# A change to a kernel

A Trainium2 kernel in Tile for eight cores. Each change is traced through the code before it is run; then its result is given, and at the end why.

## The reference

~~~python
import numpy as np
import jax
import jax.numpy as jnp
def _softmax(x, axis=-1):
    return jax.nn.softmax(x, axis=axis)
def _gelu(x):
    return jax.nn.gelu(x, approximate=True)
def _silu(x):
    return jax.nn.silu(x)
def _sigmoid(x):
    return jax.nn.sigmoid(x)
def _layernorm(x, axis=-1, eps=1e-05):
    m = jnp.mean(x, axis=axis, keepdims=True)
    v = jnp.var(x, axis=axis, keepdims=True)
    return (x - m) / jnp.sqrt(v + eps)
def _scatter_add(tgt, idx, src, axis=0):
    return tgt.at[idx].add(src)
def _segment_sum(src, seg, n):
    return jax.ops.segment_sum(src, seg, n)
kernel_name = 'mk_seq_preln_d1_jaxref_r8_dd3721'
def setup_float32(seed: int=0):
    np.random.seed(seed)
    _w = jnp.asarray
    def _L0_attn_setup():
        import jax, jax.numpy as jnp
        import numpy as np
        B, L, D_IN, D_OUT, H, WIN = (1, 256, 128, 128, 16, 64)
        D_H = D_OUT // H
        key = jax.random.key(0)
        ks = jax.random.split(key, 5)
        s = 0.02
        return {'x': jax.random.normal(ks[0], (B, L, D_IN), dtype=jnp.float32), 'Wq': jax.random.normal(ks[1], (D_IN, D_OUT), dtype=jnp.float32) * s, 'Wk': jax.random.normal(ks[2], (D_IN, D_OUT), dtype=jnp.float32) * s, 'Wv': jax.random.normal(ks[3], (D_IN, D_OUT), dtype=jnp.float32) * s, 'Wo': jax.random.normal(ks[4], (D_OUT, D_IN), dtype=jnp.float32) * s}
    _L0_attn_in = _L0_attn_setup()
    def _L0_ffn_setup():
        import jax, jax.numpy as jnp
        import numpy as np
        TOP_K = 2
        CAPACITY_FACTOR = 1.0
        key = jax.random.key(0)
        ks = jax.random.split(key, 4)
        sl, bs, hs, ffn, E = (256, 8, 128, 512, 8)
        x = jax.random.normal(ks[0], (sl, bs, hs), dtype=jnp.float32)
        w_router = jax.random.normal(ks[1], (hs, E), dtype=jnp.float32) * 0.02
        w1 = jax.random.normal(ks[2], (E, hs, ffn), dtype=jnp.float32) * 0.02
        w2 = jax.random.normal(ks[3], (E, ffn, hs), dtype=jnp.float32) * 0.02
        bias = jnp.zeros((1, 1, hs), dtype=jnp.float32)
        return {'x': x, 'w_router': w_router, 'w1': w1, 'w2': w2, 'bias': bias}
    _L0_ffn_in = _L0_ffn_setup()
    _d = {'L0_attn_x': _L0_attn_in['x'], 'L0_attn_Wq': _L0_attn_in['Wq'], 'L0_attn_Wk': _L0_attn_in['Wk'], 'L0_attn_Wv': _L0_attn_in['Wv'], 'L0_attn_Wo': _L0_attn_in['Wo'], 'L0_ffn_w_router': _L0_ffn_in['w_router'], 'L0_ffn_w1': _L0_ffn_in['w1'], 'L0_ffn_w2': _L0_ffn_in['w2'], 'L0_ffn_bias': _L0_ffn_in['bias']}
    _x0 = _d['L0_attn_x']
    _d['L0_attn_x'] = jax.random.normal(jax.random.fold_in(jax.random.key(0), 1), (8, 1024, 128), dtype=_x0.dtype)
    del _x0
    return _d
def reference_float32(L0_attn_x, L0_attn_Wq, L0_attn_Wk, L0_attn_Wv, L0_attn_Wo, L0_ffn_w_router, L0_ffn_w1, L0_ffn_w2, L0_ffn_bias):
    def _L0_attn_ref(x, Wq, Wk, Wv, Wo):
        import jax, jax.numpy as jnp
        import numpy as np
        B, L, D_IN, D_OUT, H, WIN = (1, 256, 128, 128, 16, 64)
        D_H = D_OUT // H
        Bx, Lx, _ = x.shape
        W = min(WIN, Lx)
        scale = D_H ** (-0.5)
        def split_heads(t):
            return t.reshape(Bx, Lx, H, D_H).transpose(0, 2, 1, 3)
        q = split_heads(x @ Wq)
        k = split_heads(x @ Wk)
        v = split_heads(x @ Wv)
        offsets = jnp.arange(W) - (W - 1)
        idx = jnp.arange(Lx)[:, None] + offsets[None, :]
        invalid = idx < 0
        idx = jnp.clip(idx, 0, Lx - 1)
        k_win = jnp.take(k, idx, axis=2)
        v_win = jnp.take(v, idx, axis=2)
        scores = jnp.einsum('bhld,bhlwd->bhlw', q, k_win) * scale
        scores = jnp.where(invalid[None, None, :, :], -jnp.inf, scores)
        attn = jax.nn.softmax(scores, axis=-1)
        ctx = jnp.einsum('bhlw,bhlwd->bhld', attn, v_win)
        ctx = ctx.transpose(0, 2, 1, 3).reshape(Bx, Lx, D_OUT)
        return ctx @ Wo
    def _L0_ffn_ref(x, w_router, w1, w2, bias):
        import jax, jax.numpy as jnp
        import numpy as np
        TOP_K = 2
        CAPACITY_FACTOR = 1.0
        sl, bs, hs = x.shape
        E = w_router.shape[1]
        xf = x.reshape(-1, hs)
        T = xf.shape[0]
        capacity = int(CAPACITY_FACTOR * TOP_K * T / E)
        scores = jax.nn.softmax(xf @ w_router, axis=-1)
        expert_weights, top_experts = jax.lax.top_k(scores, TOP_K)
        flat_e = top_experts.reshape(-1)
        flat_w = expert_weights.reshape(-1)
        N = flat_e.shape[0]
        order = jnp.argsort(flat_e, stable=True)
        bin_ids = flat_e[order]
        tpe = jnp.zeros((E,), jnp.int32).at[flat_e].add(1)
        starts = jnp.cumsum(tpe) - tpe
        offsets = jnp.arange(N) - starts[bin_ids]
        valid = offsets < capacity
        slot = jnp.where(valid, bin_ids * capacity + offsets, E * capacity)
        src = order // TOP_K
        xb = jnp.zeros((E * capacity + 1, hs), x.dtype).at[slot].set(xf[src])
        xb = xb[:-1].reshape(E, capacity, hs)
        h = jax.nn.gelu(jnp.einsum('ech,ehf->ecf', xb, w1))
        y = jnp.einsum('ecf,efh->ech', h, w2).reshape(E * capacity, hs)
        yv = jnp.where(valid[:, None], y[jnp.minimum(slot, E * capacity - 1)], 0.0)
        out = jnp.zeros((T, hs), x.dtype).at[src].add(flat_w[order][:, None] * yv)
        return out.reshape(sl, bs, hs) + bias
    x = L0_attn_x
    x = x + _L0_attn_ref(_layernorm(x, axis=-1), L0_attn_Wq, L0_attn_Wk, L0_attn_Wv, L0_attn_Wo)
    x = x + _L0_ffn_ref(_layernorm(x, axis=-1), L0_ffn_w_router, L0_ffn_w1, L0_ffn_w2, L0_ffn_bias)
    return x
_drawn_inputs = setup_float32
def setup_float32(seed=0):
    import zlib
    import numpy as np
    out = dict(_drawn_inputs(seed))
    spreads = {'L0_ffn_bias': (0.0, 0.1)}
    factors = {'L0_attn_Wq': 8.0,
     'L0_attn_Wk': 8.0,
     'L0_attn_Wv': 8.0,
     'L0_attn_Wo': 7.971,
     'L0_ffn_w_router': 5.303,
     'L0_ffn_w1': 4.756,
     'L0_ffn_w2': 4.689}
    for name, (base, spread) in spreads.items():
        noise = np.random.default_rng([zlib.crc32(name.encode()), seed]).standard_normal(out[name].shape)
        drawn = base * np.exp(spread * noise) if base else spread * noise
        out[name] = jnp.asarray(drawn.astype(out[name].dtype))
    for name, factor in factors.items():
        out[name] = (out[name] * factor).astype(out[name].dtype)
    return out
def setup_inputs():
    return {k: jnp.asarray(v).astype(jnp.bfloat16) for k, v in setup_float32(0).items()}
def reference(**inputs):
    out = reference_float32(**{k: v.astype(jnp.float32) for k, v in inputs.items()})
    return jax.tree.map(lambda v: v.astype(jnp.bfloat16), out)
~~~

## The kernel

This version passes the check below.

~~~python
import ml_dtypes
import numpy as np
import concourse.bass as bass
from concourse import mybir
F32 = mybir.dt.float32
BF16 = mybir.dt.bfloat16
F16 = mybir.dt.float16
ALU = mybir.AluOpType
AF = mybir.ActivationFunctionType
AX = mybir.AxisListType
CORES = ("core_a", "core_b", "hbm")
SSCALE = 2.0**-16
def input_shard_spec():
    return {"L0_attn_x": (CORES, None, None)}
def _consts():
    p = np.arange(128)
    s = p // 32
    i = p % 32
    ident = np.eye(128)
    selT = (i[:, None] == i[None, :]).astype(np.float32)
    c = np.arange(96)
    age = c[None, :] - i[:, None]
    tri = np.where((age >= 0) & (age < 64), 0.0, -30000.0)
    tri4 = np.tile(tri, (1, 4))
    hm = np.repeat(((p // 8) % 4)[:, None] == np.arange(4)[None, :], 32, axis=1)
    vm = np.repeat(s[:, None] == np.arange(4)[None, :], 8, axis=1)
    ca = np.concatenate([ident, selT, tri4, hm, vm], 1).astype(np.float16)
    iota = np.tile((1000 + np.repeat(np.arange(64), 8))[None, :], (128, 1))
    lstrict = (p[:, None] < p[None, :]).astype(np.float32)
    cb = np.concatenate([lstrict, iota], 1).astype(np.float16)
    tb = np.tile(-1e-6 * np.arange(8), (128, 2))
    cf = tb.astype(np.float32)
    sones = (((np.arange(32) // 8)[None, :] == s[:, None]) * SSCALE).astype(ml_dtypes.bfloat16)
    lt = np.repeat((np.arange(8)[None, :] < np.arange(8)[:, None]), 8, axis=1)
    return ca, cb, cf, sones, lt.astype(np.float32)
def kernel(tc, ins, outs):
    nc = tc.nc
    x, out = ins["L0_attn_x"], outs[0]
    pid = nc.sync.partition_id()
    ca_d, cb_d, cf_d, so_d, lt_d = [nc.inline_tensor(a, name=f"cst{k}") for k, a in enumerate(_consts())]
    Q = range(4)
    with (
        tc.tile_pool(name="w", bufs=1) as wp,
        tc.tile_pool(name="act", bufs=1) as ap,
        tc.tile_pool(name="tmp", bufs=2) as tp,
        tc.tile_pool(name="psb", bufs=1, space=bass.MemoryType.PSUM) as pb,
        tc.tile_pool(name="psa", bufs=2, space=bass.MemoryType.PSUM) as pa,
        tc.tile_pool(name="pss", bufs=2, space=bass.MemoryType.PSUM) as pss,
    ):
        big = pb.tile([128, 4, 512], F32, name="big")
        turn = [0]
        def half():
            turn[0] ^= 1
            return turn[0]
        accb = lambda: pa.tile([128, 512], F32, name="accb")
        sm = lambda: pss.tile([128, 512], F32, name="sm")
        sm16 = lambda: pss.tile([128, 1024], F16, name="sm16", tag="sm")
        xv = x[0].rearrange("(q p c) d -> p q c d", q=4, c=2)
        xs = [ap.tile([128, 2, 128], BF16, name=f"xs{q}") for q in Q]
        ca = wp.tile([128, 800], F16, name="ca")
        cf = wp.tile([128, 16], F32, name="cf")
        cb = wp.tile([128, 640], F16, name="cb")
        sones = wp.tile([128, 32], BF16, name="sones")
        wqkv = [wp.tile([128, 128], BF16, name=f"wqkv{k}") for k in range(4)]
        wr = wp.tile([128, 8], BF16, name="wr")
        bias = wp.tile([128, 128], BF16, name="bias")
        lt = wp.tile([128, 64], F32, name="lt")
        w1 = wp.tile([128, 8, 512], BF16, name="w1")
        w2 = wp.tile([128, 8, 4, 128], BF16, name="w2")
        nc.sync.dma_start(out=xs[0][:], in_=xv[:, 0])
        nc.scalar.dma_start(out=ca[:, 0:128], in_=ca_d[:, 0:128])
        nc.sync.dma_start(out=xs[1][:], in_=xv[:, 1])
        nc.scalar.dma_start(out=wqkv[0][:], in_=ins["L0_attn_Wq"][:, :])
        nc.sync.dma_start(out=wqkv[1][:], in_=ins["L0_attn_Wk"][:, :])
        nc.scalar.preload_act_table_set("natural_log_exp_and_others")
        nc.sync.dma_start(out=wqkv[2][:], in_=ins["L0_attn_Wv"][:, :])
        nc.sync.dma_start(out=ca[:, 128:800], in_=ca_d[:, 128:800])
        nc.sync.dma_start(out=xs[2][:], in_=xv[:, 2])
        nc.sync.dma_start(out=xs[3][:], in_=xv[:, 3])
        nc.sync.dma_start(out=sones[:], in_=so_d[:, :])
        nc.sync.dma_start(out=wqkv[3][:], in_=ins["L0_attn_Wo"][:, :])
        nc.sync.dma_start(out=wr[:], in_=ins["L0_ffn_w_router"][:, :])
        nc.sync.dma_start(out=cf[:], in_=cf_d[:, :])
        nc.sync.dma_start(out=cb[:], in_=cb_d[:, :])
        nc.sync.dma_start(out=bias[:], in_=ins["L0_ffn_bias"][0].broadcast_to([128, 128]))
        nc.sync.dma_start(out=lt[:], in_=lt_d[bass.ds(pid, 1), :].broadcast_to([128, 64]))
        ident, selT, tri4 = ca[:, 0:128], ca[:, 128:256], ca[:, 256:640]
        hm = ca[:, 640:768].rearrange("p (s i) -> p s i", s=4)
        vm = ca[:, 768:800].rearrange("p (s d) -> p s d", s=4)
        lstrict, iota = cb[:, 0:128], cb[:, 128:640]
        ones = wp.tile([128, 128], F16, name="ones")
        mhalf = wp.tile([128, 2], F32, name="mhalf")
        nc.gpsimd.memset(mhalf[:], -0.5)
        zeros = wp.tile([128, 512], F16, name="zeros")
        eps = wp.tile([128, 1], F32, name="eps")
        nc.vector.memset(eps[:], 1e-5)
        nc.vector.memset(ones[:], 1.0)
        nc.vector.memset(zeros[:], 0.0)
        for e2 in range(2):
            es = slice(4 * e2, 4 * e2 + 4)
            nc.gpsimd.dma_start(out=w1[:, es], in_=ins["L0_ffn_w1"][es].rearrange("e h f -> h e f"))
        for e2 in range(2):
            es = slice(4 * e2, 4 * e2 + 4)
            nc.gpsimd.dma_start(out=w2[:, es], in_=ins["L0_ffn_w2"][es].rearrange("e (f c) h -> f e c h", c=4))
        def layernorm(src, dst, on_act):
            st = tp.tile([128, 2, 6], F32, name="st")
            mv = tp.tile([128, 2, 2], F32, name="mv")
            for c in range(2):
                nc.vector.bn_stats(out=st[:, c], in_=src[:, c])
                nc.vector.bn_aggr(out=mv[:, c], in_=st[:, c])
            rstd = tp.tile([128, 2], F32, name="rstd")
            if on_act:
                nc.scalar.activation(rstd[:], mv[:, :, 1], AF.Ln, bias=eps[:])
                nc.scalar.activation(rstd[:], rstd[:], AF.Exp, scale=-0.5)
            else:
                nc.gpsimd.tensor_scalar(out=rstd[:], in0=mv[:, :, 1], scalar1=1e-5, scalar2=None, op0=ALU.add)
                nc.gpsimd.tensor_tensor(out=rstd[:], in0=rstd[:], in1=mhalf[:], op=ALU.pow)
            for c in range(2):
                nc.vector.tensor_scalar(
                    out=dst[:, c], in0=src[:, c], scalar1=mv[:, c, 0:1], scalar2=rstd[:, c : c + 1],
                    op0=ALU.subtract, op1=ALU.mult,
                )
        qT = [ap.tile([128, 320], F16, name=f"qT{q}") for q in Q]
        kx = [ap.tile([128, 8, 4, 32], F16, name=f"kx{q}") for q in Q]
        vx = [ap.tile([128, 8, 4, 4, 8], F16, name=f"vx{q}") for q in Q]
        nc.gpsimd.memset(qT[3][:, 256:320], 0.0)
        def head(q):
            xn = tp.tile([128, 2, 128], F16, name="xn")
            layernorm(xs[q], xn, True)
            xt_ps = sm16()
            for c in range(2):
                nc.tensor.transpose(xt_ps[:, c * 128 : (c + 1) * 128], xn[:, c], ident)
            xnT = tp.tile([128, 256], F16, name="xnT")
            nc.vector.tensor_copy(
                out=xnT[:].rearrange("p (t c) -> p c t", c=2),
                in_=xt_ps[:, 0:256].rearrange("p (c t) -> p c t", c=2),
            )
            ps = sm()
            nc.tensor.matmul(ps[:, 0:256], wqkv[0][:], xnT[:], start=True, stop=True)
            nc.tensor.matmul(ps[:, 256:512], wqkv[1][:], xnT[:], start=True, stop=True)
            kT = tp.tile([128, 256], F16, name="kT")
            nc.scalar.copy(qT[q][:, 0:256], ps[:, 0:256])
            nc.scalar.copy(kT[:], ps[:, 256:512])
            if q:
                nc.gpsimd.tensor_copy(out=qT[q - 1][:, 256:320], in_=qT[q][:, 0:64])
            nc.vector.tensor_tensor(
                out=kx[q][:], in0=kT[:].rearrange("p (b i) -> p b i", i=32).unsqueeze(2).broadcast_to([128, 8, 4, 32]),
                in1=hm.unsqueeze(1).broadcast_to([128, 8, 4, 32]), op=ALU.mult,
            )
            ps = sm()
            for b in range(8):
                for s in range(4):
                    nc.tensor.matmul(
                        ps[32 * s : 32 * s + 32, 32 * b : 32 * b + 32], xnT[:, 32 * b : 32 * b + 32],
                        wqkv[2][:].rearrange("p (g s d) -> p g s d", g=4, s=4)[:, :, s], start=True, stop=True,
                    )
            vc = tp.tile([128, 8, 4, 8], F16, name="vc")
            nc.scalar.copy(vc[:].rearrange("p b g d -> p (b g d)"), ps[:, 0:256])
            sh = [128, 32, 4, 8]
            nc.vector.tensor_tensor(
                out=vx[q][:].rearrange("p b g s d -> p (b g) s d"),
                in0=vc[:].rearrange("p b g d -> p (b g) d").unsqueeze(2).broadcast_to(sh),
                in1=vm.unsqueeze(1).broadcast_to(sh), op=ALU.mult,
            )
        acc = [None] * 4
        def attn(q):
            for u in range(4):
                if q + u == 0:
                    acc[0] = accb()
                    nc.tensor.matmul(acc[0][:], zeros[:, 0:128], zeros[:], start=True, stop=False, skip_group_check=True)
                if u == 3 and q < 3:
                    acc[q + 1] = accb()
                    nc.tensor.matmul(
                        acc[q + 1][:], zeros[:, 0:128], zeros[:], start=True, stop=False, skip_group_check=True
                    )
                o = 256 * half()
                for g in range(4):
                    r = slice(32 * g, 32 * g + 32)
                    nc.tensor.matmul(
                        big[:, g, o : o + 192], selT[r], tri4[r, 0:192], start=True, stop=False, skip_group_check=True
                    )
                for j in range(2):
                    b = 2 * u + j
                    for g in range(4):
                        r = slice(32 * g, 32 * g + 32)
                        nc.tensor.matmul(
                            big[:, g, o + j * 96 : o + (j + 1) * 96], kx[q][r, b].rearrange("p s i -> p (s i)"),
                            qT[q][r, b * 32 : b * 32 + 96], start=False, stop=True, skip_group_check=True,
                        )
                P = tp.tile([128, 4, 192], BF16, name="P", bufs=6)
                nc.scalar.activation(P[:], big[:, :, o : o + 192], AF.Exp, scale=8.0**-0.5)
                for j in range(2):
                    b = 2 * u + j
                    gb = 8 * q + b
                    for qq in (q, q + 1):
                        lo, hi = max(32 * gb, 256 * qq), min(32 * gb + 96, 256 * qq + 256)
                        if lo >= hi or qq > 3:
                            continue
                        for k in range(2):
                            for g in range(4):
                                r = slice(32 * g, 32 * g + 32)
                                lhsT = vx[q][:, b, g].rearrange("p s d -> p (s d)") if k == 0 else sones[:]
                                oo = k * 256 - 256 * qq
                                nc.tensor.matmul(
                                    acc[qq][r, lo + oo : hi + oo], lhsT,
                                    P[:, g, j * 96 + lo - 32 * gb : j * 96 + hi - 32 * gb],
                                    start=False, stop=False, skip_group_check=True,
                                )
        x2 = [ap.tile([128, 2, 128], F32, name=f"x2{q}") for q in Q]
        xf = [ap.tile([128, 2, 128], F16, name=f"xf{q}") for q in Q]
        sel = ap.tile([128, 4, 2, 8], F16, name="sel")
        lg = ap.tile([128, 4, 2, 8], F32, name="lg")
        m8 = ap.tile([128, 4, 2, 8], F32, name="m8")
        OH = [ap.tile([128, 2, 64, 8], F16, name=f"OH{q}") for q in Q]
        def post(q):
            ls = tp.tile([128, 256], F32, name="ls")
            nc.scalar.activation(ls[:], acc[q][:, 256:512], AF.Ln)
            last_exp = nc.scalar.activation(ls[:], ls[:], AF.Exp, scale=-1.0)
            if q == 3:
                pre = nc.scalar.preload_act_table_set("gelu_apprx_tanh_and_others")
                tc.add_manual_dep(
                    pre.ins, last_exp.ins.name,
                    mybir.DependencyInfo(mybir.DependencyClass.NoSync, mybir.DependencyReason.DATA), reason="table order",
                )
            ctx = tp.tile([128, 256], F16, name="ctx")
            nc.vector.scalar_tensor_tensor(
                out=ctx[:], in0=acc[q][:, 0:256], scalar=SSCALE, in1=ls[:], op0=ALU.mult, op1=ALU.mult
            )
            ps = sm()
            for c in range(2):
                nc.tensor.matmul(
                    ps[:, c * 128 : c * 128 + 128], ctx[:].rearrange("p (t c) -> p c t", c=2)[:, c], wqkv[3][:],
                    start=True, stop=True,
                )
            nc.vector.tensor_tensor(
                out=x2[q][:], in0=ps[:, 0:256].rearrange("p (c d) -> p c d", c=2), in1=xs[q][:], op=ALU.add
            )
            layernorm(x2[q], xf[q], False)
            nc.gpsimd.tensor_tensor(
                out=x2[q][:], in0=x2[q][:], in1=bias[:].unsqueeze(1).broadcast_to([128, 2, 128]), op=ALU.add
            )
            xt_ps = ps[:, 256:384].bitcast(F16)
            for c in range(2):
                nc.tensor.transpose(xt_ps[:, c * 128 : (c + 1) * 128], xf[q][:, c], ident)
            xfT = tp.tile([128, 256], F16, name="xfT")
            nc.vector.tensor_copy(out=xfT[:], in_=xt_ps[:, 0:256])
            ps = ps[:, 384:512]
            for c in range(2):
                nc.tensor.matmul(ps[:, c * 8 : c * 8 + 8], xfT[:, c * 128 : (c + 1) * 128], wr[:], start=True, stop=True)
            nc.vector.tensor_tensor(
                out=lg[:, q], in0=ps[:, 0:16].rearrange("p (c e) -> p c e", c=2),
                in1=cf[:].rearrange("p (c e) -> p c e", c=2), op=ALU.add,
            )
            for c in range(2):
                nc.vector.max(out=m8[:, q, c], in_=lg[:, q, c])
            nc.vector.tensor_tensor(
                out=sel[:, q], in0=lg[:, q], in1=m8[:, q, :, 1:2].broadcast_to([128, 2, 8]), op=ALU.is_ge
            )
            ps = ps[:, 64:128]
            nc.tensor.matmul(ps[:, 0:16], lstrict, sel[:, q].rearrange("p c e -> p (c e)"), start=True, stop=True)
            qv = tp.tile([128, 2, 8], F16, name="qv")
            nc.vector.scalar_tensor_tensor(
                out=qv[:], in0=sel[:, q], scalar=1000.0, in1=ps[:, 0:16].rearrange("p (c e) -> p c e", c=2),
                op0=ALU.mult, op1=ALU.add,
            )
            nc.vector.tensor_tensor(
                out=OH[q][:], in0=qv[:].unsqueeze(2).broadcast_to([128, 2, 64, 8]),
                in1=iota.rearrange("p (j e) -> p j e", e=8).unsqueeze(1).broadcast_to([128, 2, 64, 8]), op=ALU.is_equal,
            )
        W16 = ap.tile([128, 4, 2, 8], F16, name="W16")
        ct = ap.tile([128, 8], F32, name="ct")
        cts = ap.tile([128, 8, 8], F32, name="cts")
        def ranks(cc, recv):
            sh = [128, 4, 2, 8]
            cps = sm()
            nc.tensor.matmul(cps[:, 0:64], ones[:], sel[:].rearrange("p q c e -> p (q c e)"), start=True, stop=True)
            nc.vector.tensor_reduce(
                out=ct[:], in_=cps[:, 0:64].rearrange("p (a e) -> p e a", e=8), axis=AX.X, op=ALU.add
            )
            inc = cc.remote_dma_broadcast_einops(cts[:], ct[:], remote_sem=recv, repeat="R p f -> S p R f")
            rps = sm()
            rv = rps[:, 0:64].rearrange("p (q c e) -> p q c e", q=4, c=2)
            for c in range(2):
                nc.tensor.matmul(
                    rv, lstrict, sel[:, :, c : c + 1].broadcast_to(sh), start=(c == 0), stop=False, skip_group_check=True
                )
            nc.tensor.matmul(rv[:, :, 1], ident, sel[:, :, 0], start=False, stop=False, skip_group_check=True)
            for q in range(3):
                for c in range(2):
                    nc.tensor.matmul(
                        rps[:, 16 * (q + 1) : 64], ones[:],
                        sel[:, q, c : c + 1].broadcast_to([128, 2 * (3 - q), 8]),
                        start=False, stop=False, skip_group_check=True,
                    )
            l3 = lg[:].rearrange("p q c e -> p (q c) e")
            m3 = m8[:].rearrange("p q c e -> p (q c) e")
            d = tp.tile([128, 8, 8], F32, name="rd")
            nc.vector.tensor_tensor(out=d[:], in0=l3, in1=m3[:, :, 0:1].broadcast_to([128, 8, 8]), op=ALU.subtract)
            t = tp.tile([128, 8, 8], F32, name="rt")
            nc.scalar.activation(t[:], d[:], AF.Tanh, scale=0.5)
            nc.vector.tensor_scalar(out=d[:], in0=t[:], scalar1=-1.0, scalar2=1.0, op0=ALU.mult, op1=ALU.add)
            nc.vector.reciprocal(out=d[:], in_=d[:])
            ex = tp.tile([128, 8, 8], F32, name="rex")
            nc.vector.scalar_tensor_tensor(out=ex[:], in0=t[:], scalar=1.0, in1=d[:], op0=ALU.add, op1=ALU.mult)
            se = tp.tile([128, 8], F32, name="se")
            nc.vector.tensor_reduce(out=se[:], in_=ex[:], axis=AX.X, op=ALU.add)
            nc.vector.reciprocal(out=se[:], in_=se[:])
            s3 = sel[:].rearrange("p q c e -> p (q c) e")
            nc.vector.tensor_tensor(out=ex[:], in0=ex[:], in1=se[:].unsqueeze(2).broadcast_to([128, 8, 8]), op=ALU.mult)
            nc.vector.tensor_tensor(out=ex[:], in0=ex[:], in1=s3, op=ALU.mult)
            cc.wait_inc(recv, inc, acquire=[cts[:]])
            cm = tp.tile([128, 8, 8], F32, name="cm")
            nc.vector.tensor_tensor(out=cm[:], in0=cts[:], in1=lt[:].rearrange("p (a b) -> p a b", a=8), op=ALU.mult)
            base = tp.tile([128, 8], F32, name="base")
            nc.vector.tensor_reduce(out=base[:], in_=cm[:].rearrange("p r e -> p e r"), axis=AX.X, op=ALU.add)
            rk = tp.tile([128, 8, 8], F32, name="rk")
            nc.vector.tensor_tensor(
                out=rk[:], in0=rps[:, 0:64].rearrange("p (a e) -> p a e", e=8),
                in1=base[:].unsqueeze(1).broadcast_to([128, 8, 8]), op=ALU.add,
            )
            nc.vector.scalar_tensor_tensor(
                out=W16[:].rearrange("p q c e -> p (q c) e"), in0=rk[:], scalar=2047.5, in1=ex[:],
                op0=ALU.is_lt, op1=ALU.mult,
            )
        mine = [ap.tile([128, 256], BF16, name=f"mine{q}") for q in Q]
        every = [ap.tile([128, 8, 256], BF16, name=f"every{q}") for q in Q]
        def ffn(q):
            xg = tp.tile([128, 8, 2, 64], F16, name="xg")
            for c in range(2):
                ps = sm()
                nc.tensor.matmul(
                    ps[:], xf[q][:, c], OH[q][:, c].rearrange("p j e -> p (j e)"), start=True, stop=True
                )
                nc.vector.tensor_copy(out=xg[:, :, c], in_=ps[:].rearrange("p (j e) -> p e j", e=8))
            hT = []
            for e2 in range(4):
                hb = 2 * half()
                ps = big[:, hb : hb + 2]
                for ee in range(2):
                    e = 2 * e2 + ee
                    for f in range(4):
                        nc.tensor.matmul(
                            ps[:, ee, f * 128 : f * 128 + 128], w1[:, e].rearrange("p (f c) -> p c f", c=4)[:, f],
                            xg[:, e].rearrange("p c j -> p (c j)"), start=True, stop=True,
                        )
                h = tp.tile([128, 2, 4, 128], BF16, name="hT", bufs=6)
                nc.scalar.activation(h[:].rearrange("p a f s -> p a (f s)"), ps, AF.Gelu_apprx_tanh)
                hT.append(h)
            tps = sm16()
            for e in range(8):
                for c in range(2):
                    nc.tensor.transpose(tps[64 * c : 64 * c + 64, 128 * e : 128 * e + 128], OH[q][:, c, :, e], ident)
            OHT = tp.tile([128, 8, 128], F16, name="OHT")
            nc.vector.tensor_copy(out=OHT[:].rearrange("p e t -> p (e t)"), in_=tps[:])
            ps = sm()
            for e in range(8):
                for c in range(2):
                    nc.tensor.matmul(
                        ps[64 * c : 64 * c + 64, e : e + 1], OH[q][:, c, :, e], W16[:, q, c, e : e + 1],
                        start=True, stop=True,
                    )
            ws = tp.tile([128, 8], F32, name="ws")
            nc.vector.tensor_copy(out=ws[:], in_=ps[:, 0:8])
            ys = tp.tile([128, 8, 128], F16, name="ys")
            for e4 in range(2):
                yps = accb()
                yv = yps[:].rearrange("p (e d) -> p e d", e=4)
                for ee in range(4):
                    e = 4 * e4 + ee
                    for f in range(4):
                        nc.tensor.matmul(yv[:, ee], hT[e // 2][:, e % 2, f], w2[:, e, f], start=(f == 0), stop=(f == 3))
                nc.vector.tensor_tensor(
                    out=ys[:, 4 * e4 : 4 * e4 + 4], in0=yv,
                    in1=ws[:, 4 * e4 : 4 * e4 + 4].unsqueeze(2).broadcast_to([128, 4, 128]), op=ALU.mult,
                )
            hb = 2 * half()
            ops = big[:, hb : hb + 2]
            for e in range(8):
                for c in range(2):
                    nc.tensor.matmul(
                        ops[:, c, 0:128], OHT[64 * c : 64 * c + 64, e], ys[64 * c : 64 * c + 64, e],
                        start=(e == 0), stop=(e == 7),
                    )
            nc.vector.tensor_tensor(
                out=mine[q][:].rearrange("p (c d) -> p c d", c=2), in0=ops[:, :, 0:128], in1=x2[q][:], op=ALU.add
            )
        def ship(q, cc, sem):
            inc = cc.remote_dma_broadcast_einops(every[q][:], mine[q][:], remote_sem=sem, repeat="R p f -> S p R f")
            cc.wait_inc(sem, inc, acquire=[every[q][:]])
            nc.sync.dma_start(
                out=out[:, 256 * q : 256 * q + 256, :].rearrange("r (p c) d -> p r (c d)", c=2), in_=every[q][:]
            )
        with tc.collective(
            replica_groups=[list(range(8))], shared_outs=[cts[:]] + [e[:] for e in every], sems=5
        ) as cc:
            head(0)
            head(1)
            attn(0)
            head(2)
            attn(1)
            head(3)
            post(0)
            attn(2)
            post(1)
            attn(3)
            post(2)
            post(3)
            ranks(cc, cc.sems[0])
            for q in Q:
                ffn(q)
                ship(q, cc, cc.sems[1 + q])
~~~

## The check

Each version is built for the chip and then run in the instruction-level simulator with its race detector on. The run must end, and the outputs must be finite and agree with the reference within bounds. A version can fail by a data race, a semaphore race, a deadlock, NaN or inf, wrong values, a read of memory that it has not written, or a refusal by the build. The simulator fills memory that was never written with NaN and refuses most reads of bytes that still belong to an earlier tile. Tile gives a tile its slot at its first write; tiles of one tag take their slots in the order in which the code first writes them, while other ready work may be reordered; a deadlock over slots is found when the kernel is built.

## Change 1, to the kernel above

~~~diff
--- before.py
+++ after.py
@@ -43,15 +43,11 @@
         tc.tile_pool(name="w", bufs=1) as wp,
         tc.tile_pool(name="act", bufs=1) as ap,
         tc.tile_pool(name="tmp", bufs=2) as tp,
-        tc.tile_pool(name="psb", bufs=1, space=bass.MemoryType.PSUM) as pb,
+        tc.tile_pool(name="psb", bufs=2, space=bass.MemoryType.PSUM) as pb,
         tc.tile_pool(name="psa", bufs=2, space=bass.MemoryType.PSUM) as pa,
         tc.tile_pool(name="pss", bufs=2, space=bass.MemoryType.PSUM) as pss,
     ):
-        big = pb.tile([128, 4, 512], F32, name="big")
-        turn = [0]
-        def half():
-            turn[0] ^= 1
-            return turn[0]
+        big = lambda: pb.tile([128, 2, 512], F32, name="big")
         accb = lambda: pa.tile([128, 512], F32, name="accb")
         sm = lambda: pss.tile([128, 512], F32, name="sm")
         sm16 = lambda: pss.tile([128, 1024], F16, name="sm16", tag="sm")
@@ -163,34 +159,39 @@
                 in1=vm.unsqueeze(1).broadcast_to(sh), op=ALU.mult,
             )
         acc = [None] * 4
+        tri2 = tri4.rearrange("p (j k c) -> p j k c", j=4, k=3)[:, :, 0:3:2]
         def attn(q):
-            for u in range(4):
+            for u in range(2):
                 if q + u == 0:
                     acc[0] = accb()
                     nc.tensor.matmul(acc[0][:], zeros[:, 0:128], zeros[:], start=True, stop=False, skip_group_check=True)
-                if u == 3 and q < 3:
+                if u == 1 and q < 3:
                     acc[q + 1] = accb()
                     nc.tensor.matmul(
                         acc[q + 1][:], zeros[:, 0:128], zeros[:], start=True, stop=False, skip_group_check=True
                     )
-                o = 256 * half()
-                for g in range(4):
-                    r = slice(32 * g, 32 * g + 32)
-                    nc.tensor.matmul(
-                        big[:, g, o : o + 192], selT[r], tri4[r, 0:192], start=True, stop=False, skip_group_check=True
-                    )
-                for j in range(2):
-                    b = 2 * u + j
+                ps = [big(), big()]
+                for j in range(4):
+                    b = 4 * u + j
                     for g in range(4):
                         r = slice(32 * g, 32 * g + 32)
                         nc.tensor.matmul(
-                            big[:, g, o + j * 96 : o + (j + 1) * 96], kx[q][r, b].rearrange("p s i -> p (s i)"),
-                            qT[q][r, b * 32 : b * 32 + 96], start=False, stop=True, skip_group_check=True,
+                            ps[g // 2][:, g % 2, j * 96 : (j + 1) * 96], kx[q][r, b].rearrange("p s i -> p (s i)"),
+                            qT[q][r, b * 32 : b * 32 + 96], start=True, stop=False, skip_group_check=True,
                         )
-                P = tp.tile([128, 4, 192], BF16, name="P", bufs=6)
-                nc.scalar.activation(P[:], big[:, :, o : o + 192], AF.Exp, scale=8.0**-0.5)
-                for j in range(2):
-                    b = 2 * u + j
+                for g in range(4):
+                    r = slice(32 * g, 32 * g + 32)
+                    nc.tensor.matmul(
+                        ps[g // 2][:, g % 2, 0:384].rearrange("p (j k c) -> p j k c", j=4, k=3)[:, :, 0:3:2],
+                        selT[r], tri2[r], start=False, stop=True, skip_group_check=True,
+                    )
+                Ps = []
+                for gp in range(2):
+                    P = tp.tile([128, 2, 384], BF16, name="P", bufs=6)
+                    nc.scalar.activation(P[:], ps[gp][:, :, 0:384], AF.Exp, scale=8.0**-0.5)
+                    Ps.append(P)
+                for j in range(4):
+                    b = 4 * u + j
                     gb = 8 * q + b
                     for qq in (q, q + 1):
                         lo, hi = max(32 * gb, 256 * qq), min(32 * gb + 96, 256 * qq + 256)
@@ -203,7 +204,7 @@
                                 oo = k * 256 - 256 * qq
                                 nc.tensor.matmul(
                                     acc[qq][r, lo + oo : hi + oo], lhsT,
-                                    P[:, g, j * 96 + lo - 32 * gb : j * 96 + hi - 32 * gb],
+                                    Ps[g // 2][:, g % 2, j * 96 + lo - 32 * gb : j * 96 + hi - 32 * gb],
                                     start=False, stop=False, skip_group_check=True,
                                 )
         x2 = [ap.tile([128, 2, 128], F32, name=f"x2{q}") for q in Q]
@@ -334,8 +335,7 @@
                 nc.vector.tensor_copy(out=xg[:, :, c], in_=ps[:].rearrange("p (j e) -> p e j", e=8))
             hT = []
             for e2 in range(4):
-                hb = 2 * half()
-                ps = big[:, hb : hb + 2]
+                ps = big()
                 for ee in range(2):
                     e = 2 * e2 + ee
                     for f in range(4):
@@ -344,7 +344,7 @@
                             xg[:, e].rearrange("p c j -> p (c j)"), start=True, stop=True,
                         )
                 h = tp.tile([128, 2, 4, 128], BF16, name="hT", bufs=6)
-                nc.scalar.activation(h[:].rearrange("p a f s -> p a (f s)"), ps, AF.Gelu_apprx_tanh)
+                nc.scalar.activation(h[:].rearrange("p a f s -> p a (f s)"), ps[:], AF.Gelu_apprx_tanh)
                 hT.append(h)
             tps = sm16()
             for e in range(8):
@@ -373,8 +373,7 @@
                     out=ys[:, 4 * e4 : 4 * e4 + 4], in0=yv,
                     in1=ws[:, 4 * e4 : 4 * e4 + 4].unsqueeze(2).broadcast_to([128, 4, 128]), op=ALU.mult,
                 )
-            hb = 2 * half()
-            ops = big[:, hb : hb + 2]
+            ops = big()
             for e in range(8):
                 for c in range(2):
                     nc.tensor.matmul(
~~~

### Trace

**Step 1. The hunks in order.**
- Pools: `psb` goes from `bufs=1` to `bufs=2`. `big` becomes a lambda making a `[128, 2, 512]` F32 tile under tag `big`. `turn` and `half` go.
- `attn` setup: `tri2` is a strided view of `tri4`. The `u` loop runs 2 trips instead of 4, and `acc[q+1]` is opened at `u == 1`.
- `attn` scores: four key blocks per trip fill two `big` tiles. The score matmuls come first with `start=True, stop=False`. One mask matmul per `g` follows with `start=False, stop=True`.
- `attn` exp: two `P` tiles `[128, 2, 384]` under the same tag, 6 buffers.
- `attn` context: the moving operand becomes `Ps[g // 2][:, g % 2, ...]`.
- `ffn`: `ps` and `ops` are fresh `big()` tiles, and the Gelu reads `ps[:]`.

**Step 2. PSUM space.** One `big` tile is 2 × 512 × 4 = 4096 bytes per partition, so 2 banks. Two slots take 4 banks, `accb` 2 and `sm` 2. The sum is 8 banks of 8, which fits.

**Step 3. Shapes of the mask view.** `tri4` is `ca[:, 256:640]`, 384 columns, split as j=4, k=3, c=32. `[:, :, 0:3:2]` keeps k = 0 and 2, giving `[128, 4, 2, 32]`, N = 256. The output view of `ps[g // 2][:, g % 2, 0:384]` has the same shape inside one bank. `selT[r]` is 32 × 128, so all 128 output partitions are written. Is dropping k = 1 right? There c runs 32..63 and i runs 0..31, so `age` lies in 1..63 and the mask is 0 by `(age >= 0) & (age < 64)`. The omission is sound in value. Chunk 0 holds the masked future, chunk 2 the masked far past.

**Step 4. Banks and row tiles.** g = 0, 1 go to the two banks of `ps[0]`, g = 2, 3 to those of `ps[1]`. Row tile 32g therefore always owns its own bank, for both score and mask matmuls. Two row tiles never write one bank together, so no collision arises among TensorE writes. Exp on ACT reads the tiles that these matmuls wrote, a dependency that Tile tracks.

**Step 5. Does the accumulation survive the new order?** Take q = 0, u = 0, g = 0, bank 0 of `ps[0]`. The writes in that bank come in this order:
- j = 0: columns 0..95, `start=True`
- j = 1: columns 96..191, `start=True`
- j = 2: columns 192..287, `start=True`
- j = 3: columns 288..383, `start=True`
- mask: columns {0..31, 64..95} of each 96-block, `start=False`

The Trainium skill's PSUM page says that a first matmul clears the written-bits of the whole 2 KiB bank over the quadrants it writes, not only of its own columns, and leaves the data alone. Each score matmul writes M = 128 partitions (`kx[q][r, b]` is 4 × 32 columns), so all four quadrants are cleared every time.

Bits by hand:
- after j = 0: set on 0..95
- after j = 1: cleared everywhere, then set on 96..191
- after j = 2: set only on 192..287
- after j = 3: set only on 288..383

The score data of j = 0, 1, 2 is still there, but with clear bits.

**Step 6. The mask matmul on those bits.** With `start=False` a matmul adds where the bit is set and overwrites where it is clear.
- j = 3, columns 288..319 and 352..383: set, so score + mask. Correct.
- j = 0, columns 0..31 and 64..95: clear, so the score is replaced by the bare mask, 0 or -30000.
- j = 1, columns 96..127 and 160..191: likewise replaced.
- j = 2, columns 192..223 and 256..287: likewise replaced.

The k = 1 chunks (32..63, 128..159, 224..255) are not named by the mask matmul and keep their scores.

Could another order save it? The mask overlaps all four score blocks' columns, so it follows each of them. Any order of the four score matmuls leaves just one block's bits set at the end, so three of four blocks lose two chunks on every schedule. The removed code opened each range with one mask matmul over all 192 columns, and both score matmuls then used `start=False`; there the bits were set before any addition. `skip_group_check=True` stands on every matmul here, so no group check is requested that would complain.

**Step 7. The middle and last trips.** q = 1, u = 1 covers b = 4..7: b = 4, 5, 6 lose chunks 0 and 2, and b = 7 is right. q = 3, u = 1 behaves the same; its queries past 1024 come from the zeroed `qT[3][:, 256:320]` and are dropped by `hi`. The fault is present in all 8 trips and in every bank.

**Step 8. Effect on values.** For replaced, unmasked entries the logit is 0, so exp gives 1 instead of exp(score/√8). Masked entries are still near exp(-10607) = 0. How large are the lost logits? With Wq and Wk at 0.02 × 8 = 0.16 and a layernormed row of 128, q and k entries have spread about 0.16 × 11.3 = 1.8. A dot product over 8 dims has spread about 3.28 × 2.83 = 9.3, and after the `8.0**-0.5` scale about 3.3. The softmax is therefore far from flat, and setting about half of the window's logits to 0 changes the context strongly. That feeds `x2`, the router logits and the top-2 choice.

Does anything become non-finite? `Ln` reads a sum of nonnegative exps; the diagonal entry contributes 1 or its true exp, so the sum stays positive. Everything remains finite.

**Step 9. Remaining places.**
- `acc`: at q = 1, u = 1, `acc[2]` takes the slot of `acc[0]`. That slot is freed by the `Ln` and `ctx` reads of `post(0)`, later in the code. Those reads need only `attn(0)`'s matmuls plus tags `ls` and `ctx`, neither of which waits on `acc[2]`, so no cycle forms. `acc[3]` against `post(1)` is alike.
- `big` slots: first writes are `ps[0]` at g = 0, `ps[1]` at g = 2; each is freed by its own exp.
- `P`: exp reads 0..383, all written, and the last slice ends at 3·96 + 96 = 384, in bounds.
- `ffn`: Gelu reads `[128, 2, 512]`, all eight 128-column pieces written, each a closed single matmul. `ops[:, c, 0:128]` puts c = 0 and c = 1 in different banks, so their interleaved groups do not clear each other.

**Step 10. Weighing.** Space, shapes, slot order and operand legality all close. The one fault is the bank-wide clearing by the repeated `start=True` ahead of a `start=False` mask. It is certain on every schedule, raises no error on the chip, and leaves finite numbers. The forecast is wrong values, first arising in the attention scores.

Verdict before the run: it gives wrong values (chance of passing: 4 in 100).

### Result

The version gave wrong values.

~~~text
AssertionError: relative error 6.767446e-01 > 2e-2
assert 0.6767445706320178 < 0.02
~~~

## Trying a fix

Steps 5 and 6 found it: each score matmul's `start=True` clears the bank's bits, so the mask replaces scores of j = 0, 1, 2. The relative error 0.6767 against 2e-2 fits that. Only j = 0 may clear; the mask can stay last.

~~~diff
--- before.py
+++ after.py
@@ -178,5 +178,5 @@
                         nc.tensor.matmul(
                             ps[g // 2][:, g % 2, j * 96 : (j + 1) * 96], kx[q][r, b].rearrange("p s i -> p (s i)"),
-                            qT[q][r, b * 32 : b * 32 + 96], start=True, stop=False, skip_group_check=True,
+                            qT[q][r, b * 32 : b * 32 + 96], start=(j == 0), stop=False, skip_group_check=True,
                         )
                 for g in range(4):
~~~

In each bank j = 0 clears the bits, and j = 1, 2, 3 overwrite their own clear columns and set them. The mask then adds on all 256 columns it names. Space and slots do not change. The new risk is order: the four score matmuls write disjoint columns, so the patch needs j = 0 first on the queue. Program order gives that, and j = 0 needs no later input than its successors. Chance of passing: 88 in 100.

The patched version passed the check.

The run confirms values within bounds, with no race reported; the patched version was not run on a chip. The patch cures the fault and gives up no part of the change: the mask stays last with 256 columns. It rests on queue order among disjoint columns. "Only j = 0 may clear" holds for that order of issue; a mask issued first could clear instead. The code shows no other place to mend.

## Why change 1 failed

The Trainium skill's PSUM page states the deciding rule, measured on trn2: a first matmul clears the written-bits of the whole 2 KiB bank in every quadrant it writes, and leaves the data. A later matmul without that flag overwrites where the bits are clear, and no error is raised. Before the change the mask matmul opened all 192 columns, and both score matmuls followed with `start=False`.

The trace in hindsight. The forecast was right, by the true cause. Steps 5 and 6 decided it.

One claim is false. Step 8: "setting about half of the window's logits to 0". Half, 32 of 64, holds only for query blocks 0 and 2 of each four. Blocks 1 and 3 lose about 16, since the scores of key block j = 3 survive, so the average is about 24 of 64. The conclusion does not depend on it.

Steps 2, 8 and 9 expected no build refusal, non-finite value or deadlock. Both runs bear that out, and the patched version kept the space and slots that they counted.

To carry over. When the mask and score matmuls of one PSUM bank are reordered, write down the written-bits of the whole bank, quadrant by quadrant, after every `start=True`: a `start=False` addition holds only if no `start=True` matmul that writes the same bank and quadrant comes between it and the write it adds to, and a single opener, issued first, ensures that.
